# A change to a kernel

A Trainium2 kernel in raw Bass. Each change is traced through the code before it is run; then its result is given, and at the end why.

## The inputs

From the reference program:

~~~python
kernel_name = 'mk_seq_postln_d4_jaxref_r8_6eb67b'
~~~

The reference program's inputs, by name, type and shape:

~~~text
L0_attn_x: float32 [16, 256, 128]
L0_attn_Wq: float32 [128, 128]
L0_attn_bq: float32 [128]
L0_attn_Wk: float32 [128, 128]
L0_attn_bk: float32 [128]
L0_attn_Wv: float32 [128, 128]
L0_attn_bv: float32 [128]
L0_attn_Wo: float32 [128, 128]
L0_attn_bo: float32 [128]
L0_ffn_router_w: float32 [128, 8]
L0_ffn_w1: float32 [8, 128, 512]
L0_ffn_b1: float32 [8, 512]
L0_ffn_w2: float32 [8, 512, 128]
L0_ffn_b2: float32 [8, 128]
L1_attn_W: float32 [384, 128]
L1_attn_b: float32 [384]
L1_ffn_W_r: float32 [128, 128]
L1_ffn_W_k: float32 [128, 128]
L1_ffn_W_v: float32 [128, 128]
L1_ffn_mu_r: float32 [128]
L1_ffn_mu_k: float32 [128]
L2_attn_Wq: float32 [128, 128]
L2_attn_Wk: float32 [128, 128]
L2_attn_Wv: float32 [128, 128]
L2_attn_Wo: float32 [128, 128]
L2_ffn_W_r: float32 [128, 128]
L2_ffn_W_k: float32 [128, 128]
L2_ffn_W_v: float32 [128, 128]
L2_ffn_mu_r: float32 [128]
L2_ffn_mu_k: float32 [128]
L3_attn_W_q: float32 [128, 64]
L3_attn_W_k: float32 [128, 64]
L3_attn_W_v: float32 [128, 64]
L3_attn_W_o: float32 [64, 128]
L3_ffn_gate_w: float32 [16, 128]
L3_ffn_w1: float32 [16, 128, 512]
L3_ffn_w2: float32 [16, 512, 128]
~~~

## The kernel

This version passes the check below. Parts that the changes do not touch are left out, as marked.

~~~python
from contextlib import ExitStack
import numpy as np
import concourse.bass as bass
from concourse import mybir
P = 128
D = 128
SEQS = 16
S = 256
TILES = SEQS * S // P
HEADS = 16
DH = D // HEADS
SLOTS = 4
# ... lines 13 to 21 left out
HIDE = -1e30
# ... lines 23 to 37 left out
        self.n, self.slot, self.least, self.turn = n, slot, least, turn
    def back(self, k):
        return self.n - (k if isinstance(self.n, int) else min(k, self.least))
def sweep(eng, lags, step, n=SEQS, lead=0):
    def peeled(s):
        step(lambda k: Seq(s - k, (s - k) % SLOTS, s - k, (s - k) // SLOTS) if 0 <= s - k < n else None)
    first = lags - 1 + lead
# ... lines 45 to 66 left out
def wait(eng, sem, n):
    if isinstance(n, int) and n <= 0:
        return
    eng.wait_ge(sem, n)
def wait_apart(eng, sem, n, passed):
    wait(eng, sem, n)
    eng.sem_inc(passed, 1)
def post_norm_stack(nc, x, mats, cols, rows, router0, pack0,
                    w_l3, wo_l3, gate, pack3, out):
    with ExitStack() as ctx:
        def sb(name, shape, dt=F32, at=ctx):
            return at.enter_context(nc.sbuf_tensor(name, shape, dt))
        def sem(name):
            return ctx.enter_context(nc.semaphore(name))
# ... lines 81 to 83 left out
        row1 = sb("row1", [1, len(ROWS) * D])
        rowb = sb("rowb", [P, len(ROWS), D])
        ident = sb("ident", [P, P])
# ... lines 87 to 94 stand in the diff
        xt = [sb(f"xt{i}", [P, 1 + S]) for i in range(SLOTS)]
        every = Norm(sb, sem, "")
        mixed = Norm(sb, sem, "_m")
        res, res_sb, ln_x = every.res, every.res_sb, every.ln_x
        zero_col = sb("zero_col", [P, 1])
# ... lines 100 to 111 left out
        base3 = sb("base3", [P, 2, E3])
        dump = sb("dump", [P, TILES])
        upto16 = sb("upto16", [P, P], BF16)
# ... lines 115 to 122 stand in the diff
        topi = [sb(f"topi{i}", [P, 2, 8], U32) for i in range(2)]
        topf = [sb(f"topf{i}", [P, 2, 8]) for i in range(2)]
        oh = [sb(f"oh{i}", [P, 2, 2, EM]) for i in range(2)]
# ... lines 126 to 132 left out
        place = [sb(f"place{i}", [P, 2, 2], U32) for i in range(SLOTS)]
        weight = sb("weight", [P, TILES, 2])
        sm = [sb(f"sm{i}", [P, 4, 2]) for i in range(2)]
# ... lines 136 to 156 stand in the diff
        p1 = psum("p1", [P, 512])
        pt = psum("pt", [P, 2, 512])
        pm = psum("pm", [P, 2, 512])
        po = psum("po", [P, 2, 512])
        passed = sem("passed")
        consts = sem("consts")
        consts_v = sem("consts_v")
# ... lines 164 to 178 left out
        stacked = [sem(f"stacked{i}") for i in range(SLOTS)]
        ms_ps = sem("ms_ps")
        ms_max = sem("ms_max")
        m_parts = sem("m_parts")
        mt_ps = sem("mt_ps")
        mt_sb = sem("mt_sb")
        mrows = [sem(f"mrows{i}") for i in range(SLOTS)]
        ts_ps = sem("ts_ps")
        e_sb = sem("e_sb")
# ... lines 188 to 193 left out
        ont_ps = sem("ont_ps")
        ont_sb = sem("ont_sb")
        y_ps = sem("y_ps")
# ... lines 197 to 208 stand in the diff
            return cv[:, COLS.index(name):COLS.index(name) + 1]
        def row(name):
            return rowb[:, ROWS.index(name), :]
        def load_x(sp, q, done, normed):
            if normed == "mixed":
                wait_apart(sp, mixed.ln_x, 2 * (q.n + 1), passed)
            else:
                if normed:
                    wait_apart(sp, ln_x, 2 * (normed - SEQS + q.n + 1), passed)
# ... lines 218 to 221 left out
            wait_apart(sp, xt_ps, done + q.back(3), passed)
            sp.dma_start(xs[q.slot][:, :, 0:D], xg[:, bass.ds(2 * q.n, 2), :]).then_inc(x_loaded[q.slot], 16)
        def transpose_x(pe, q, done):
            pe.wait_ge(x_loaded[q.slot], 16 * (done // SLOTS + q.turn + 1))
            pe.transpose(p0[:, 0:P], xs[q.slot][:, 0, 0:D], ident[:, :])
            pe.transpose(p0[:, P:S], xs[q.slot][:, 1, 0:D], ident[:, :]).then_inc(xt_ps, 1)
        def copy_xt(act, q, done):
            act.wait_ge(xt_ps, done + q.n + 1)
            nc.scalar.copy(xt[q.slot][:, 1:1 + S], p0[:, 0:S]).then_inc(xt_sb, 1)
        def norm_stats(dve, q, done, of=None):
            of = of or every
            dve.wait_ge(of.res_sb, done + q.n + 1)
            for t in range(2):
                nc.vector.bn_stats(of.st[q.slot][:, t, :], of.res[q.slot][:, t, :]).then_inc(of.ln_st, 1)
            for t in range(2):
                wait_apart(dve, of.ln_st, 2 * (done + q.n) + 1 + t, passed)
                nc.vector.bn_aggr(of.mv[q.slot][:, t, :], of.st[q.slot][:, t, :]).then_inc(of.ln_mv, 1)
        def norm_rstd(pool, q, done, of=None):
            of = of or every
            wait_apart(pool, of.ln_mv, 2 * (done + q.n + 1), passed)
            nc.gpsimd.tensor_scalar(of.ve[q.slot][:, :, :], of.mv[q.slot][:, :, 1:2], EPS, None,
                                    ALU.add).then_inc(of.ln_ve, 1)
            pool.wait_ge(of.ln_ve, done + q.n + 1)
            nc.gpsimd.tensor_tensor(of.rstd[q.slot][:, :, :], of.ve[q.slot][:, :, :],
                                    half[:, :].unsqueeze(2), ALU.pow).then_inc(of.ln_rs, 1)
        def norm_apply(dve, q, done, of=None):
            of = of or every
            dve.wait_ge(of.ln_rs, done + q.n + 1)
            for t in range(2):
                nc.vector.tensor_scalar(xg[:, bass.ds(2 * q.n + t, 1), :], of.res[q.slot][:, t:t + 1, :],
                                        of.mv[q.slot][:, t, 0:1], of.rstd[q.slot][:, t, :],
                                        ALU.subtract, ALU.mult).then_inc(of.ln_x, 1)
        M0 = 1
        T0 = 4
        V0 = T0 + 1
        def heads_sync(sp, a, g, n, routed):
            def step(at):
                if (q := at(0)):
# ... lines 260 to 276 stand in the diff
                    for c in range(2):
                        sp.dma_start(xr[q.slot][:, c, :, 0:D], xg[:, bass.ds(2 * q.n, 2), :]
# ... lines 279 to 322 stand in the diff
                pe.wait_ge(v_sb, 2 * (a + q.n + 1))
                if j == 0:
                    wait(pe, o_sb, a + q.n)
                lo = kt * P if causal else 0
                for i in range(4):
                    c0 = (b % 2) * S
                    last = pe.matmul(po[32 * i:32 * i + 32, b // 2, c0 + lo:c0 + S],
                                     va[q.slot][:, kt, 4 * b + i, :], ex[j % 2][:, i, lo:S],
                                     start=(kt == 0), stop=(kt == 1))
                last.then_inc(pv_ps, 1)
            def between(at, j, u):
# ... lines 334 to 352 left out
                if (j, u) == (1, 1) and (q := at(3)):
                    if at(0):
                        pe.wait_ge(xt_sb, g + at(0).n + 1)
# ... lines 356 to 364 stand in the diff
                    for t in range(2):
                        last = pe.matmul(p0[:, t * P:t * P + P], xt[q.slot][:, 1 + t * P:1 + t * P + P],
                                         mat(f"v{layer}"), start=True, stop=True)
                    last.then_inc(v_ps, 1)
                if routed and (j, u) == (3, 0) and (q := at(6)):
# ... lines 370 to 377 left out
                    pe.wait_ge(xr_loaded[q.slot], 32 * (q.turn + 1))
                    for t in range(2):
                        last = pe.transpose(p0[:, t * P:t * P + P], xr[q.slot][:, 0, t, 0:D], ident[:, :])
                    last.then_inc(xrt_ps, 1)
                if routed and (j, u) == (4, 1):
                    if (q := at(7)):
                        if at(6):
                            pe.wait_ge(xrt_sb, at(6).n + 1)
                        ranks_tensor(pe, q, 0, E0, p0[:, S:S + 2 * E0])
# ... lines 387 to 397 left out
                if j == 6 and (q := at(4)):
# ... lines 399 to 413 left out
                    for b in range(4):
                        last = pe.transpose((p0, p1)[u][:, b * P:b * P + P], ob[:, b, u * P:u * P + P], ident[:, :])
                    if u == 1:
                        last.then_inc(ot_ps, 1)
                if (j, u) == (7, 1) and (q := at(4)):
                    pe.wait_ge(o_nrm, 2 * (a + q.n + 1))
                    for t in range(2):
                        last = pe.transpose(p0[:, t * P:t * P + P], on[q.slot % 2][:, t, :], ident[:, :])
                    last.then_inc(ont_ps, 1)
# ... lines 423 to 432 stand in the diff
            sweep(pe, 9 if routed else 6, step)
        def n_of(layer):
            return 0 if layer == 0 else 3 * SEQS
        def heads_scalar(act, a, g, causal, routed):
            def exps(q, j):
                wait(act, pv_ps, 8 * (a + q.n) + j - 1)
# ... lines 439 to 445 stand in the diff
                for j in range(8):
                    if j == V0 and (q := at(4)):
                        act.wait_ge(pv_ps, 8 * (a + q.n + 1))
                        wait(act, ot_ps, a + q.n)
                        nc.scalar.copy(ob[:, :, :], po[:, :, :].rearrange("p a (b k) -> p (a b) k", k=S)
                                       ).then_inc(o_sb, 1)
                    if (q := at(3) if j >= T0 else at(4)):
                        exps(q, (j - T0) % 8)
                    if j == 0 and (q := at(0)):
                        copy_xt(act, q, g)
# ... lines 456 to 462 stand in the diff
                        if (old := at(2)):
                            act.wait_ge(stacked[old.slot], SPLITS * (a // SLOTS + old.turn + 1))
                        nc.scalar.copy(parts[q.slot % 2][:, 0, :, :], qk[q.slot % 2][:, :, :]).then_inc(parts_act, 1)
                    if j == 3 and (q := at(0)):
                        act.wait_ge(parts_pool, 2 * (a + q.n) + 1)
                        nc.scalar.copy(parts[q.slot % 2][:, 1, :, :], rem[q.slot % 2][:, :, :]).then_inc(parts_act, 1)
                    if j == 7 and (q := at(4)):
                        act.wait_ge(ont_ps, a + q.n + 1)
                        wait(act, y_ps, a + q.back(1))
                        nc.scalar.copy(ont[q.slot % 2][:, :], p0[:, 0:S]).then_inc(ont_sb, 1)
                    if routed and j == 3 and (q := at(6)):
                        act.wait_ge(xrt_ps, q.n + 1)
                        wait(act, lg_ps, q.back(1))
                        nc.scalar.copy(xrt[q.slot % 2][:, :], p0[:, 0:S]).then_inc(xrt_sb, 1)
# ... lines 477 to 479 left out
        def heads_vector(dve, a, n, causal, layer, routed):
            def row_max(q, j):
                b, qt = j // 2, j % 2
                if j == 0:
                    wait(dve, m_parts, 4 * (a + q.back(1)))
# ... lines 485 to 491 stand in the diff
                s = q.slot % 2
# ... lines 493 to 507 stand in the diff
                    if (q := at(2) if j >= M0 else at(3)):
                        row_max(q, (j - M0) % 8)
# ... lines 510 to 520 left out
                    if j == M0 - 1 and (q := at(3)):
# ... lines 522 to 524 left out
                    if j == 1 and (q := at(0)):
                        dve.wait_ge(qk_ps, a + q.n + 1)
                        wait(dve, parts_pool, 2 * (a + q.back(1)))
                        c = float(DH) ** -0.5
# ... lines 529 to 537 left out
                    if j == 2 and (q := at(1)):
                        dve.wait_ge(v_ps, a + q.n + 1)
                        for t in range(2):
                            v = p0[:, t * P:t * P + P].rearrange("p (h d) -> p h d", h=HEADS)
                            dst = va[q.slot][:, t, :, 0:DH]
# ... lines 543 to 545 left out
                            else:
                                nc.vector.tensor_copy(dst, v).then_inc(v_sb, 1)
                    if j == 2 and (q := at(5)):
                        norm_apply(dve, q, n)
                    if j == 6 and (q := at(4)):
                        dve.wait_ge(ot_ps, a + q.n + 1)
                        for t, bank in ((0, p0), (1, p1)):
                            o = bank[:, :].rearrange("p (h d) -> p h d", d=32)
                            r = rc[q.slot % 2][:, t, :]
                            if layer == 2:
                                nc.vector.tensor_scalar(r.unsqueeze(2), o[:, :, DH:DH + 1], 1e-12, None,
# ... lines 557 to 559 left out
                            else:
                                nc.vector.reciprocal(r.unsqueeze(2), o[:, :, DH:DH + 1]).then_inc(o_rc2, 1)
                        for t, bank in ((0, p0), (1, p1)):
                            dve.wait_ge(o_rc2, 2 * (a + q.n) + t + 1)
                            o = bank[:, :].rearrange("p (h d) -> p h d", d=32)
                            nc.vector.tensor_tensor(on[q.slot % 2][:, t, :].rearrange("p (h d) -> p h d", h=HEADS),
                                                    o[:, :, 0:DH],
                                                    rc[q.slot % 2][:, t, :].unsqueeze(2).to_broadcast([P, HEADS, DH]),
                                                    ALU.mult).then_inc(o_nrm, 1)
                    if routed:
# ... lines 570 to 573 left out
                        if j >= 3 and (q := at(7)):
                            put(dve, q, 0, E0, 2, base0, p0[:, S:S + 2 * E0], j - 3)
                        if j < 2 and (q := at(8)):
# ... lines 577 to 587 stand in the diff
                if routed and (q := at(8)):
                    wait_apart(pool, place_sb, q.n + 1, passed)
                    number(pool, q, 0, xr[q.slot][:, :, :, D:D + 1])
                    scatter(pool, q, 0, xr[q.slot][:, 0], xs0)
                if (q := at(0)):
                    s = q.slot % 2
                    pool.wait_ge(parts_act, 2 * (a + q.n) + 1)
                    nc.gpsimd.tensor_tensor(rem[s][:, :, :], qk[s][:, :, :], parts[s][:, 0, :, :],
                                            ALU.subtract).then_inc(parts_pool, 1)
                    pool.wait_ge(parts_act, 2 * (a + q.n + 1))
                    nc.gpsimd.tensor_tensor(parts[s][:, 2, :, :], rem[s][:, :, :], parts[s][:, 1, :, :],
# ... lines 599 to 624 left out
        def single_tensor(pe, g, n):
            def step(at):
# ... lines 627 to 647 left out
                if (q := at(0)):
# ... lines 649 to 652 left out
                    pe.matmul(p1[:, S:2 * S], mat("k1"), xq, start=True, stop=True).then_inc(kq_ps, 1)
# ... lines 654 to 679 left out
        def single_vector(dve, n):
            def step(at):
# ... lines 682 to 699 left out
                if (q := at(0)):
# ... lines 701 to 703 left out
                    nc.vector.tensor_tensor(v1[s][:, :, :], pt0[:, 0:S].rearrange("p (t d) -> p t d", t=2),
                                            row("bv1").unsqueeze(1).to_broadcast([P, 2, D]), ALU.add).then_inc(v1_sb, 1)
# ... lines 706 to 824 left out
        def linear_tensor(pe, g, n):
            def step(at):
# ... lines 827 to 832 left out
                if (q := at(2)):
# ... lines 834 to 836 left out
                    k0, k1 = tok[q.slot][:, 0, 1, :], tok[q.slot][:, 1, 1, :]
                    pe.matmul(po0[:, 0:LD], am[s][:, 0, :], k0, start=True, stop=True)
                    pe.matmul(po0[:, LD:2 * LD], am[s][:, 1, :], k0, start=True, stop=False)
                    pe.matmul(po0[:, LD:2 * LD], am[s][:, 2, :], k1, start=False, stop=True).then_inc(o3_ps, 1)
                if (q := at(1)):
# ... lines 842 to 849 left out
                    k0, k1 = tok[q.slot][:, 0, 1, :], tok[q.slot][:, 1, 1, :]
                    pe.matmul(pm0[:, 0:LD], upto[:, 0, :], k0, start=True, stop=True)
                    pe.matmul(pm0[:, LD:2 * LD], upto[:, 1, :], k0, start=True, stop=False)
                    pe.matmul(pm0[:, LD:2 * LD], upto[:, 0, :], k1, start=False, stop=True).then_inc(z3_ps, 1)
                if (q := at(2)):
# ... lines 855 to 857 left out
                    pe.transpose(po1[:, 0:P], o3[q.slot % 2][:, :, :].rearrange("p t d -> p (t d)"),
                                 ident[:, :]).then_inc(ot3_ps, 1)
                if (q := at(0)):
# ... lines 861 to 866 left out
                    pe.matmul(p0[0:LD, S:2 * S], wl[:, 2, :], xq, start=True, stop=True).then_inc(t3_ps, 1)
# ... lines 868 to 881 left out
        def linear_scalar(act, g):
            def step(at):
# ... lines 884 to 886 left out
                if (q := at(2)):
                    act.wait_ge(ot3_ps, q.n + 1)
                    wait(act, y3_ps, q.back(1))
                    nc.scalar.copy(ot3[q.slot % 2][:, :], po1[:, 0:P]).then_inc(ot3_sb, 1)
                if (q := at(0)):
# ... lines 892 to 894 left out
                    nc.scalar.copy(vt3[s][:, :], p0[0:LD, S:2 * S]).then_inc(vt3_sb, 1)
# ... lines 896 to 901 left out
        def linear_vector(dve, n):
            def step(at):
# ... lines 904 to 910 left out
                if (q := at(1)):
                    s = q.slot % 2
                    dve.wait_ge(a3_ps, q.n + 1)
                    nc.vector.tensor_tensor(am[s][:, 0:2, :], pt1[:, 0:S].rearrange("p (a b) -> p a b", a=2),
                                            upto[:, :, :], ALU.mult).then_inc(am_sb, 1)
# ... lines 916 to 1030 left out
        def put(dve, q, a, E, choices, base, bank, part):
# ... lines 1032 to 1076 left out
            else:
# ... lines 1078 to 1092 left out
                elif part == 4:
                    dve.wait_ge(pl_sb, k + 1)
                    nc.vector.tensor_scalar(keep, pl[s][:, 0, :], float(CAP3), None, ALU.is_le).then_inc(wt_sb, 1)
# ... lines 1096 to 1105 left out
                elif part == 7:
                    dve.wait_ge(wt_sb, w0 + 7)
                    wait(dve, scattered[q.slot], 64 * (SEQS // SLOTS) + 32 * q.turn)
# ... lines 1109 to 1121 left out
        def ranks_tensor(pe, q, a, E, bank):
# ... lines 1123 to 1130 left out
            pe.matmul(bank[:, E:2 * E], ones16[:, :], before, start=False, stop=True).then_inc(rank_ps, 1)
# ... lines 1132 to 1136 left out
        def number(pool, q, a, ids):
            nc.gpsimd.tensor_scalar(ids, ids, float(SLOTS * S), None, ALU.add).then_inc(numbered, 1)
            wait_apart(pool, numbered, a + q.n + 1, passed)
# ... lines 1140 to 1145 left out
        def route_pool(pool, a, rows):
            def step(at):
                if (q := at(2)):
                    wait_apart(pool, place_sb, a + q.n + 1, passed)
# ... lines 1150 to 1169 left out
        def list_tensor(pe):
            pe.wait_ge(seen_sb, SEQS + 1)
            pe.wait_ge(lg_sb, SEQS)
            pe.matmul(p1[:, 0:E0], ones16[:, :], seen[0][:, 0:E0], start=True, stop=True).then_inc(count_ps, 1)
# ... lines 1174 to 1200 left out
        def list_sync(sp):
            sp.wait_ge(list_sb, 1)
            for e in range(E0):
                c = sp.value_load(count_i[0:1, e:e + 1], min_val=0, max_val=CAP0)
                sp.dma_start(xs0[bass.ds(c + e * ROOM0, S), :].rearrange("(p r) d -> p (r d)", p=P),
                             zt[:, 0:2 * RW]).then_inc(tails, 16)
# ... lines 1207 to 1222 left out
        def experts_sync(sp, a, first):
# ... lines 1224 to 1234 left out
            for s in scattered:
                sp.wait_ge(s, 64 * SEQS // SLOTS if first else (64 + 32) * SEQS // SLOTS)
            if first:
                sp.wait_ge(tails, 16 * E0)
            sp.wait_ge(zeroed, 16 if first else 32)
            def step(at):
                if (q := at(1)) and (first or not (isinstance(q.n, int) and q.n < SLOTS)):
                    e = sp.value_load(g_exp[0:1, bass.ds(q.n, 1)], min_val=0, max_val=E0 - 1) if first else q.n
                    wait_apart(sp, yt_sb, a + q.back(3), passed)
                    load_weights(q.slot, e)
                if (q := at(0)):
# ... lines 1246 to 1249 left out
                    wait_apart(sp, to_row_sb, a + q.back(3), passed)
# ... lines 1251 to 1256 left out
        def experts_tensor(pe, a, T, n):
            hb = [pt0, pt1, pm0, pm1]
            def step(at):
                if (q := at(0)):
                    wait(pe, xet_sb, a + q.n)
                    pe.wait_ge(rows_in_sb[q.slot], 16 * (NG // SLOTS) + 32 * (q.turn + 1) if a else 16 * (q.turn + 1))
# ... lines 1263 to 1265 left out
                if (q := at(1)):
                    pe.wait_ge(xet_sb, a + q.n + 1)
                    pe.wait_ge(weights_in[q.slot], 16 * (a // SLOTS + q.turn + 1))
# ... lines 1269 to 1297 left out
        def experts_vector(dve, a, T, n, biased):
# ... lines 1299 to 1301 left out
            def step(at):
                if (q := at(0)):
                    dve.wait_ge(xet_ps, a + q.n + 1)
                    wait(dve, he_ps, 4 * (a + q.back(1)))
                    nc.vector.tensor_copy(xet[q.slot % 2][:, 0:T], p0[:, 0:T]).then_inc(xet_sb, 1)
                if (q := at(2)):
# ... lines 1308 to 1314 left out
                    wait(dve, grp_out[q.slot], outs + 16 * k * q.turn)
# ... lines 1316 to 1319 left out
                if (q := at(3)):
                    dve.wait_ge(ye_ps, a + q.n + 1)
                    wait(dve, grp_out[q.slot], outs + 16 * k * q.turn)
# ... lines 1323 to 1334 left out
        def experts_pool(pool, a, T, n, rows):
            if a:
                pool.wait_ge(zeroed, 48)
            def step(at):
                if (q := at(3)):
                    pool.wait_ge(to_row_sb, a + q.n + 1)
                    wait_apart(pool, ye_sb, a + q.n + 1, passed)
# ... lines 1342 to 1346 left out
        def combine_sync(sp, a, choices, rows, outs_done, lags, then):
            for s in grp_out:
                sp.wait_ge(s, outs_done)
            def step(at):
                if (q := at(0)):
                    wait_apart(sp, mixed.res_sb, a + q.back(3), passed)
# ... lines 1353 to 1365 left out
        def combine_vector(dve, a, choices, got, then=None):
            def step(at):
# ... lines 1368 to 1375 left out
                if (q := at(2)):
                    dve.wait_ge(wrow_sb, a + q.n + 1)
                    dve.wait_ge(gathered[q.slot], got // SLOTS + 16 * choices * (q.turn + 1))
                    src = xg[:, bass.ds(2 * q.n, 2), :]
                    if choices == 2:
# ... lines 1381 to 1385 left out
                        src = part[q.slot % 2][:, :, :]
                    for t in range(2):
                        last = nc.vector.scalar_tensor_tensor(mixed.res[q.slot][:, t:t + 1, :],
                                                              yr[q.slot][:, t, choices - 1:choices, :],
                                                              wrow[q.slot][:, t, choices - 1:choices],
                                                              src[:, t:t + 1, :], ALU.mult, ALU.add)
# ... lines 1392 to 1402 left out
        def load_x_combined(sp, g):
            def then(at):
                if (q := at(4)):
# ... lines 1406 to 1412 stand in the diff
            sp.dma_start(xg[:, 0:2 * FIRST, :], x[0:2 * FIRST].rearrange("t p d -> p t d")).then_inc(x_first, 16)
            sp.dma_start(wm[:, :, :], mats.rearrange("p (m d) -> p m d", d=D)).then_inc(w_in, 16)
            sp.dma_start(cv[:, :], cols).then_inc(w_in, 16)
# ... lines 1416 to 1423 left out
            sp.wait_ge(consts, CONSTS)
            sp.dma_start(xs0[E0 * ROOM0:E0 * ROOM0 + 8 * S, :].rearrange("(e p r) d -> p e (r d)", p=P, e=8),
                         zt[:, 0:2 * RW].unsqueeze(1).to_broadcast([P, 8, 2 * RW])).then_inc(zeroed, 16)
            list_sync(sp)
            experts_sync(sp, 0, True)
            sp.dma_start(xs3[0:E3 * CAP3, :].rearrange("n d -> (n d)").rearrange("(e p k) -> p e k", p=P, e=E3),
                         zt[:, :].unsqueeze(1).to_broadcast([P, E3, CAP3 * RW // P])).then_inc(zeroed, 16)
            sp.dma_start(yd3[SPARE:SPARE + SEQS * S, :].rearrange("n d -> (n d)").rearrange("(e p k) -> p e k", p=P, e=SEQS),
                         zt[:, 0:2 * D].unsqueeze(1).to_broadcast([P, SEQS, 2 * D])).then_inc(zeroed, 16)
# ... lines 1433 to 1441 left out
        def _(pe):
            pe.wait_ge(w_in, W_IN)
            pe.wait_ge(consts, CONSTS)
            pe.wait_ge(consts_v, CONSTS_V)
            pe.matmul(po0[:, 0:3 * D], ones[0:1, :], row1[:, :], start=True, stop=True).then_inc(rows_ps, 1)
# ... lines 1447 to 1469 left out
        def _(dve):
            for i in range(SLOTS):
# ... lines 1472 to 1479 stand in the diff
            dve.wait_ge(rows_ps, 1)
            for i in range(len(ROWS)):
                nc.vector.tensor_copy(rowb[:, i, :], po0[:, i * D:i * D + D]).then_inc(rows_sb, 1)
            dve.wait_ge(rows_sb, len(ROWS))
            dve.wait_ge(consts_v, CONSTS_V)
# ... lines 1485 to 1497 left out
            experts_vector(dve, NG, CAP3, E3, False)
            combine_vector(dve, N, 1, 32 * N)
# ... lines 1500 to 1509 stand in the diff
                                pattern=[[-1, P]], channel_multiplier=1).then_inc(consts, 1)
# ... lines 1511 to 1520 stand in the diff
            g.iota(dump[:, :], [[P, TILES]], base=DUMP, channel_multiplier=1, **ig).then_inc(consts, 1)
            g.iota(base0[:, :, :], [[0, 2], [ROOM0, E0]], base=-1, channel_multiplier=0, **ig).then_inc(consts, 1)
            g.iota(base3[:, :, :], [[0, 2], [CAP3, E3]], base=-1, channel_multiplier=0, **ig).then_inc(consts, 1)
# ... lines 1524 to 1526 left out
            pool.wait_ge(cleared, CLEARED + 2 * SLOTS)
            for i in range(SLOTS):
                g.iota(xr[i][:, :, :, D:D + 1], [[SEQS * S, 2], [P, 2], [0, 1]], base=SPARE + (i - SLOTS) * S,
                       channel_multiplier=1, **ig).then_inc(consts, 1)
                g.iota(xs[i][:, :, D:D + 1], [[P, 2], [0, 1]], base=SPARE + (i - SLOTS) * S,
                       channel_multiplier=1, **ig).then_inc(consts, 1)
            g.iota(spare[:, :, :], [[4 * P, SLOTS], [P, 4]], base=0, channel_multiplier=1, **ig).then_inc(consts, 1)
            pool.wait_ge(consts, CONSTS + 2 * SLOTS + 1)
# ... lines 1535 to 1592 left out
~~~

## The check

Each version is built for the chip and then run in the instruction-level simulator with its race detector on. The run must end, and the outputs must be finite and agree with the reference within bounds. A version can fail by a data race, a semaphore race, a deadlock, NaN or inf, wrong values, a read of memory that it has not written, or a refusal by the build. The simulator fills memory that was never written with NaN and refuses most reads of bytes that still belong to an earlier tile.

## Change 1, to the kernel above

~~~diff
--- before.py
+++ after.py
@@ -87,8 +87,9 @@
         ident16 = sb("ident16", [P, P], BF16)
         ones = sb("ones", [P, P])
         upto = sb("upto", [P, 2, P])
-        hide_k = sb("hide_k", [P, P], BF16)
-        hide_q = sb("hide_q", [P, P], BF16)
+        half_id = sb("half_id", [P, 2, P], BF16)
+        hide_k = sb("hide_k", [P, 2, P], BF16)
+        hide_q = sb("hide_q", [P, 2, P], BF16)
         half = sb("half", [P, 2])
         omu = sb("omu", [P, 4])
         xs = [sb(f"xs{i}", [P, 2, RW]) for i in range(SLOTS)]
@@ -115,8 +116,8 @@
         ones16 = sb("ones16", [P, P], BF16)
         zt = sb("zt", [P, CAP3 * RW // P])
         spare = sb("spare", [P, SLOTS, 4])
-        STACK, MAX_AT = 48, 96
-        ks = [sb(f"ks{i}", [MAX_AT + 3, HEADS, S], BF16) for i in range(SLOTS)]
+        STACK, HALF, HP = 48, P // 2, HEADS // 2
+        ks = [sb(f"ks{i}", [P, HP, S], BF16) for i in range(SLOTS)]
         va = [sb(f"va{i}", [P, 2, HEADS, 32]) for i in range(SLOTS)]
         lg = [sb(f"lg{i}", [P, 2, EM]) for i in range(2)]
         top = [sb(f"top{i}", [P, 2, 8]) for i in range(2)]
@@ -136,21 +137,22 @@
         gs = [sb(f"gs{i}", [P, 2, EM]) for i in range(2)]
         run = [sb(f"run{i}", [P, EM]) for i in range(2)]
         with ExitStack() as mem:
-            qs = [sb(f"qs{i}", [MAX_AT + 3, HEADS, S], BF16, mem) for i in range(SLOTS)]
+            qs = [sb(f"qs{i}", [P, HP, S], BF16, mem) for i in range(SLOTS)]
             ex = [sb(f"ex{i}", [P, 4, S], F32, mem) for i in range(2)]
             qk = [sb(f"qk{i}", [P, 2, S], F32, mem) for i in range(2)]
             rem = [sb(f"rem{i}", [P, 2, S], F32, mem) for i in range(2)]
             parts = [sb(f"parts{i}", [P, 3, 2, S], BF16, mem) for i in range(2)]
-            mx = [sb(f"mx{i}", [P, 2, HEADS], F32, mem) for i in range(2)]
-            mr = [sb(f"mr{i}", [P, 2, HEADS], F32, mem) for i in range(2)]
-            mp = [sb(f"mp{i}", [P, 2, 3, HEADS], BF16, mem) for i in range(2)]
-            mt = [sb(f"mt{i}", [96, P], BF16, mem) for i in range(2)]
+            mx = [sb(f"mx{i}", [P, 2, 2, HP], F32, mem) for i in range(2)]
+            mr = [sb(f"mr{i}", [P, 2, 2, HP], F32, mem) for i in range(2)]
+            mp = [sb(f"mp{i}", [P, 2, 2, 3, HP], BF16, mem) for i in range(2)]
+            mt = [sb(f"mt{i}", [STACK, S], BF16, mem) for i in range(2)]
             ob = sb("ob", [P, 4, S], F32, mem)
             rc = [sb(f"rc{i}", [P, 2, HEADS], F32, mem) for i in range(2)]
             on = [sb(f"on{i}", [P, 2, D], F32, mem) for i in range(2)]
             ont = [sb(f"ont{i}", [P, S], F32, mem) for i in range(2)]
             xb = [sb(f"xb{i}", [P, 2, D], F32, mem) for i in range(SLOTS)]
-        PAIRS = [(0, 0), (1, 0), (2, 0), (0, 1), (1, 1), (0, 2)]
+        PRODUCTS = 6
+        scr = nc.dram_tensor("scr", (SLOTS, 2, PRODUCTS, P, S), BF16).ap()
         def psum(name, shape, dt=F32):
             return ctx.enter_context(nc.psum_tensor(name, shape, dt))
         p0 = psum("p0", [P, 512])
@@ -197,12 +199,12 @@
         xb_sb = sem("xb_sb")
         W_IN = 16 * 8
         FIRST = 2
-        CONSTS = 11
+        CONSTS = 21
         cleared = sem("cleared")
         xr_loaded = [sem(f"xr_loaded{i}") for i in range(SLOTS)]
         xrt_ps, xrt_sb = sem("xrt_ps"), sem("xrt_sb")
-        stack_zero = sem("stack_zero")
-        SPLITS = 16 * 2 * len(PAIRS)
+        to_scr = sem("to_scr")
+        SPLITS = 16 * 4
         def mat(name):
             return wm[:, MATS.index(name), :]
         def col(name):
@@ -260,17 +262,28 @@
                     load_x(sp, q, g, n)
                 if (q := at(4)):
                     sp.wait_ge(mt_sb, a + q.n + 1)
-                    for t in range(2):
-                        sp.dma_start(qs[q.slot][MAX_AT:MAX_AT + 3, :, t * P:t * P + P],
-                                     mt[q.slot % 2][STACK * t:STACK * t + STACK, :]).then_inc(mrows[q.slot], 16)
+                    for of_pair in range(2):
+                        r = HALF * of_pair + STACK
+                        sp.dma_start(qs[q.slot][r:r + 3, :, :],
+                                     mt[q.slot % 2][3 * HP * of_pair:3 * HP * (of_pair + 1), :]).then_inc(mrows[q.slot], 16)
                 if (q := at(1)):
                     wait_apart(sp, parts_pool, 2 * (a + q.n + 1), passed)
+                    if a == 0:
+                        sp.wait_ge(consts_v, CONSTS_V)
+                    s = q.slot % 2
+                    for c, n_c in ((0, 3), (3, 2), (5, 1)):
+                        sp.dma_start(scr[q.slot, 0, c:c + n_c].rearrange("c p k -> p c k"), parts[s][:, 0:n_c, 0, :]
+                                     ).then_inc(to_scr, 16)
+                        sp.dma_start(scr[q.slot, 1, c:c + n_c].rearrange("c p k -> p c k"),
+                                     parts[s][:, 3 - n_c:4 - n_c, 1, :].to_broadcast([P, n_c, S])).then_inc(to_scr, 16)
+                    wait_apart(sp, to_scr, 16 * PRODUCTS * (a + q.n + 1), passed)
                     wait_apart(sp, ts_ps, 16 * (a + q.back(3)), passed)
-                    sp.wait_ge(stack_zero, SLOTS * (2 if a == 0 else 3))
-                    for r, of in enumerate(PAIRS):
-                        for i, stack in enumerate((qs, ks)):
-                            sp.dma_start(stack[q.slot][r * DH:r * DH + DH, :, :].rearrange("r h k -> r (h k)"),
-                                         parts[q.slot % 2][:, of[i], i, :]).then_inc(stacked[q.slot], 16)
+                    for i, stack in enumerate((qs, ks)):
+                        src = scr[q.slot, i].rearrange("c (d h g) k -> (c d) h g k", h=HP, g=2)
+                        for of_pair in range(2):
+                            r = HALF * of_pair
+                            sp.dma_start(stack[q.slot][r:r + STACK, :, :], src[:, :, of_pair, :]
+                                         ).then_inc(stacked[q.slot], 16)
                 if routed and (q := at(6)):
                     wait_apart(sp, ln_x, 2 * (n + q.n + 1), passed)
                     wait_apart(sp, scattered[q.slot], 64 * q.turn, passed)
@@ -279,44 +292,65 @@
                                      ).then_inc(xr_loaded[q.slot], 16)
             sweep(sp, 7, step, lead=SLOTS if routed else 0)
         def heads_tensor(pe, a, g, causal, layer, routed):
-            def scores_t(q, j, u):
-                b, kt = j // 2, j % 2
-                pe.wait_ge(stacked[q.slot], SPLITS * (a // SLOTS + q.turn + 1))
-                pe.wait_ge(mrows[q.slot], 32 * (a // SLOTS + q.turn + 1))
-                wait(pe, e_sb, 16 * (a + q.n) + 2 * j + u - 1)
-                for i in (2 * u, 2 * u + 1):
-                    h = 4 * b + i
-                    dst = pt[:, i // 2, (i % 2) * S:(i % 2) * S + S]
-                    lhs = ks[q.slot][:, h, kt * P:kt * P + P]
-                    rhs = qs[q.slot][:, h, :]
-                    if not causal:
-                        last = pe.matmul(dst, lhs, rhs, start=True, stop=True)
-                        continue
-                    d0 = kt * P
-                    pe.matmul(dst[:, d0:d0 + P], ident16[:, :], hide_k[:, :], start=True, stop=False)
-                    last = pe.matmul(dst[:, d0:d0 + P], lhs, rhs[:, d0:d0 + P], start=False, stop=True)
-                    if kt == 0:
-                        last = pe.matmul(dst[:, P:S], lhs, rhs[:, P:S], start=True, stop=True)
-                last.then_inc(ts_ps, 1)
-            def scores_m(q, j, u):
-                b, qt = j // 2, j % 2
-                if j == 0:
-                    pe.wait_ge(stacked[q.slot], SPLITS * (a // SLOTS + q.turn + 1))
-                wait(pe, ms_max, 16 * (a + q.n) + 2 * j + u - 1)
-                for i in (2 * u, 2 * u + 1):
-                    h = 4 * b + i
-                    dst = pm[:, i // 2, (i % 2) * S:(i % 2) * S + S]
-                    lhs = qs[q.slot][0:MAX_AT, h, qt * P:qt * P + P]
-                    rhs = ks[q.slot][0:MAX_AT, h, :]
-                    if not causal:
-                        last = pe.matmul(dst, lhs, rhs, start=True, stop=True)
-                        continue
-                    d0 = qt * P
-                    if qt == 1:
-                        pe.matmul(dst[:, 0:P], lhs, rhs[:, 0:P], start=True, stop=True)
-                    pe.matmul(dst[:, d0:d0 + P], ident16[:, :], hide_q[:, :], start=True, stop=False)
-                    last = pe.matmul(dst[:, d0:d0 + P], lhs, rhs[:, d0:d0 + P], start=False, stop=True)
-                last.then_inc(ms_ps, 1)
+            def half(stack, q, g, k, at_head):
+                return stack[q.slot][HALF * g:HALF * g + k, at_head, :]
+            def scores(qt, jt, qm, jm, u):
+                gm, gt = u, 1 - u
+                mine, theirs = pm[:, u, :], pt[:, u, :]
+                bm, qtile = jm // 2, jm % 2
+                bt, ktile = jt // 2, jt % 2
+                if qt:
+                    pe.wait_ge(stacked[qt.slot], SPLITS * (a // SLOTS + qt.turn + 1))
+                    pe.wait_ge(mrows[qt.slot], 32 * (a // SLOTS + qt.turn + 1))
+                    wait(pe, e_sb, 16 * (a + qt.n) + 2 * jt + u - 1)
+                if qm:
+                    if jm == 0:
+                        pe.wait_ge(stacked[qm.slot], SPLITS * (a // SLOTS + qm.turn + 1))
+                    wait(pe, ms_max, 16 * (a + qm.n) + 2 * jm + u - 1)
+                if causal:
+                    at_q, at_k = qtile * P, ktile * P
+                    rows_m, rows_t = slice(HALF * gm, HALF * gm + HALF), slice(HALF * gt, HALF * gt + HALF)
+                    for first in (True, False):
+                        lo = 0 if first else HALF
+                        if qm:
+                            dst = mine.rearrange("p (e k) -> p e k", k=S)[:, :, at_q + lo:at_q + P]
+                            pe.matmul(dst, half_id[rows_m, lo // HALF, :],
+                                      hide_q[rows_m, lo // HALF:lo // HALF + 1, lo:P].to_broadcast([HALF, 2, P - lo]),
+                                      start=first, stop=False)
+                        if qt:
+                            dst = theirs.rearrange("p (e k) -> p e k", k=S)[:, :, at_k:at_k + P - lo]
+                            pe.matmul(dst, half_id[rows_t, 1 - lo // HALF, :],
+                                      hide_k[rows_t, 1 - lo // HALF:2 - lo // HALF, 0:P - lo].to_broadcast([HALF, 2, P - lo]),
+                                      start=first, stop=False)
+                for e in range(2):
+                    if qm:
+                        keys = half(ks, qm, gm, STACK, 2 * bm + e)
+                        queries = half(qs, qm, gm, STACK, 2 * bm + e)[:, qtile * P:qtile * P + P]
+                        k0, k1 = (qtile * P, qtile * P + P) if causal else (0, S)
+                        last_m = pe.matmul(mine[:, e * S + k0:e * S + k1], queries, keys[:, k0:k1],
+                                           start=not causal, stop=e == 1 or not causal)
+                    if qt:
+                        keys = half(ks, qt, gt, STACK + 3, 2 * bt + e)[:, ktile * P:ktile * P + P]
+                        queries = half(qs, qt, gt, STACK + 3, 2 * bt + e)
+                        k0, k1 = (ktile * P, ktile * P + P) if causal else (0, S)
+                        last_t = pe.matmul(theirs[:, e * S + k0:e * S + k1], keys, queries[:, k0:k1],
+                                           start=not causal, stop=e == 1 or not causal)
+                if causal:
+                    for e in range(2):
+                        if qm and qtile == 1:
+                            keys = half(ks, qm, gm, STACK, 2 * bm + e)
+                            queries = half(qs, qm, gm, STACK, 2 * bm + e)
+                            last_m = pe.matmul(mine[:, e * S:e * S + P], queries[:, P:S], keys[:, 0:P],
+                                               start=True, stop=True)
+                        if qt and ktile == 0:
+                            keys = half(ks, qt, gt, STACK + 3, 2 * bt + e)
+                            queries = half(qs, qt, gt, STACK + 3, 2 * bt + e)
+                            last_t = pe.matmul(theirs[:, e * S + P:e * S + S], keys[:, 0:P], queries[:, P:S],
+                                               start=True, stop=True)
+                if qm:
+                    last_m.then_inc(ms_ps, 1)
+                if qt:
+                    last_t.then_inc(ts_ps, 1)
             def times_v(q, j):
                 b, kt = j // 2, j % 2
                 pe.wait_ge(e_sb, 16 * (a + q.n) + 2 * j + 2)
@@ -356,9 +390,11 @@
                     elif at(2):
                         pe.wait_ge(v_sb, 2 * (a + at(2).n + 1))
                     wait_apart(pe, m_parts, 4 * (a + q.n + 1), passed)
-                    pe.transpose(p0[0:96, S:2 * S].bitcast(BF16)[:, 0:P],
-                                 mp[q.slot % 2][:, :, :, :].rearrange("p t c h -> p (t c h)"),
-                                 ident16[:, :]).then_inc(mt_ps, 1)
+                    for t in range(2):
+                        last = pe.transpose(p0[0:STACK, S:2 * S].bitcast(BF16)[:, t * P:t * P + P],
+                                            mp[q.slot % 2][:, t, :, :, :].rearrange("p g c h -> p (g c h)"),
+                                            ident16[:, :])
+                    last.then_inc(mt_ps, 1)
                 if (j, u) == (2, 0) and (q := at(1)):
                     if at(3):
                         pe.wait_ge(mt_sb, a + at(3).n + 1)
@@ -423,10 +459,7 @@
             def step(at):
                 for j in range(8):
                     for u in range(2):
-                        if (q := at(3) if j >= T0 else at(4)):
-                            scores_t(q, (j - T0) % 8, u)
-                        if (q := at(2) if j >= M0 else at(3)):
-                            scores_m(q, (j - M0) % 8, u)
+                        scores(at(3) if j >= T0 else at(4), (j - T0) % 8, at(2) if j >= M0 else at(3), (j - M0) % 8, u)
                         between(at, j, u)
                     if (q := at(3) if j >= V0 else at(4)):
                         times_v(q, (j - V0) % 8)
@@ -439,7 +472,7 @@
                 lo = P if causal and j % 2 else 0
                 for u in range(2):
                     act.wait_ge(ts_ps, 16 * (a + q.n) + 2 * j + u + 1)
-                    nc.scalar.activation(ex[j % 2][:, 2 * u:2 * u + 2, lo:S],
+                    nc.scalar.activation(ex[j % 2][:, :, :].rearrange("p (e g) k -> p g e k", g=2)[:, 1 - u, :, lo:S],
                                          pt[:, u, :].rearrange("p (b k) -> p b k", k=S)[:, :, lo:S],
                                          ACT.Exp).then_inc(e_sb, 1)
             def step(at):
@@ -456,7 +489,7 @@
                     if j == 1 and (q := at(3)):
                         act.wait_ge(mt_ps, a + q.n + 1)
                         wait(act, ts_ps, 16 * (a + q.back(1)))
-                        nc.scalar.copy(mt[q.slot % 2][:, :], p0[0:96, S:2 * S].bitcast(BF16)[:, 0:P]
+                        nc.scalar.copy(mt[q.slot % 2][:, :], p0[0:STACK, S:2 * S].bitcast(BF16)[:, 0:S]
                                        ).then_inc(mt_sb, 1)
                     if j == 2 and (q := at(0)):
                         act.wait_ge(qk_sb, 2 * (a + q.n + 1))
@@ -485,7 +518,7 @@
                 hi = P if causal and qt == 0 else S
                 for u in range(2):
                     dve.wait_ge(ms_ps, 16 * (a + q.n) + 2 * j + u + 1)
-                    nc.vector.tensor_reduce(mx[q.slot % 2][:, qt, 4 * b + 2 * u:4 * b + 2 * u + 2],
+                    nc.vector.tensor_reduce(mx[q.slot % 2][:, qt, u, 2 * b:2 * b + 2],
                                             pm[:, u, :].rearrange("p (b k) -> p b k", k=S)[:, :, 0:hi],
                                             AX.X, ALU.max).then_inc(ms_max, 1)
             def split_max(q):
@@ -493,15 +526,15 @@
                 k = 4 * (a + q.n)
                 dve.wait_ge(ms_max, 16 * (a + q.n + 1))
                 wait(dve, mt_ps, a + q.back(1))
-                nc.vector.tensor_scalar(mp[s][:, :, 0, :], mx[s][:, :, :], -1.0, None,
+                nc.vector.tensor_scalar(mp[s][:, :, :, 0, :], mx[s][:, :, :, :], -1.0, None,
                                         ALU.mult).then_inc(m_parts, 1)
                 dve.wait_ge(m_parts, k + 1)
-                nc.vector.scalar_tensor_tensor(mr[s][:, :, :], mx[s][:, :, :], -1.0, mp[s][:, :, 0, :],
+                nc.vector.scalar_tensor_tensor(mr[s][:, :, :, :], mx[s][:, :, :, :], -1.0, mp[s][:, :, :, 0, :],
                                                ALU.mult, ALU.subtract).then_inc(m_parts, 1)
                 dve.wait_ge(m_parts, k + 2)
-                nc.vector.tensor_copy(mp[s][:, :, 1, :], mr[s][:, :, :]).then_inc(m_parts, 1)
+                nc.vector.tensor_copy(mp[s][:, :, :, 1, :], mr[s][:, :, :, :]).then_inc(m_parts, 1)
                 dve.wait_ge(m_parts, k + 3)
-                nc.vector.tensor_tensor(mp[s][:, :, 2, :], mr[s][:, :, :], mp[s][:, :, 1, :],
+                nc.vector.tensor_tensor(mp[s][:, :, :, 2, :], mr[s][:, :, :, :], mp[s][:, :, :, 1, :],
                                         ALU.subtract).then_inc(m_parts, 1)
             def step(at):
                 for j in range(8):
@@ -577,11 +610,6 @@
                             put(dve, q, 0, E0, 2, base0, p0[:, S:S + 2 * E0], j + 5)
             sweep(dve, 9 if routed else 6, step, lead=SLOTS if routed else 0)
         def heads_pool(pool, a, n, layer, routed):
-            for i in range(SLOTS):
-                stacks = (qs, ks) if a == 0 else (qs,)
-                for stack in stacks:
-                    nc.gpsimd.memset(stack[i][0:MAX_AT, :, :].rearrange("p h k -> p (h k)").bitcast(F32),
-                                     0.0).then_inc(stack_zero, 1)
             def step(at):
                 if (q := at(5)):
                     norm_rstd(pool, q, n)
@@ -1406,7 +1434,7 @@
                     load_x(sp, q, g, "mixed")
             combine_sync(sp, 0, 2, yd0, OUTS0, 5, then)
         N = SEQS
-        CONSTS_V = 4 * SLOTS + 1
+        CONSTS_V = 5 * SLOTS + 1
         block = ctx.enter_context(nc.Block())
         @block.sync
         def _(sp):
@@ -1472,8 +1500,9 @@
                 nc.vector.memset(va[i][:, :, :, DH:DH + 1], 1.0).then_inc(consts_v, 1)
                 nc.vector.memset(va[i][:, :, :, DH + 1:], 0.0).then_inc(consts_v, 1)
                 nc.vector.memset(xt[i][:, 0:1], 0.0).then_inc(consts_v, 1)
-                nc.vector.memset(ks[i][MAX_AT:MAX_AT + 3, :, :].rearrange("p h k -> p (h k)").bitcast(F32),
-                                 float(np.uint32(0x3F803F80).view(np.float32))).then_inc(consts_v, 1)
+                for g in range(2):
+                    nc.vector.memset(ks[i][HALF * g + 32:HALF * g + HALF, :, :].rearrange("p h k -> p (h k)").bitcast(F32),
+                                     float(np.uint32(0x3F803F80).view(np.float32))).then_inc(consts_v, 1)
             dve.wait_ge(w_in, W_IN)
             nc.vector.tensor_scalar(omu[:, :], cv[:, COLS.index("mr1"):COLS.index("mr1") + 4], -1.0, 1.0,
                                     ALU.mult, ALU.add).then_inc(consts_v, 1)
@@ -1500,10 +1529,10 @@
         @block.gpsimd
         def _(pool):
             g = nc.gpsimd
-            for t, v in ((ident, 0.0), (ones, 1.0), (upto, 1.0), (hide_k, 0.0), (hide_q, 0.0), (half, -0.5),
-                         (zt, 0.0), (zero_col, 0.0), (ones16, 1.0), (upto16, 1.0), (ident16, 0.0)):
+            for t, v in ((ident, 0.0), (ones, 1.0), (upto, 1.0), (hide_k, 0.0), (hide_q, HIDE), (half, -0.5),
+                         (zt, 0.0), (zero_col, 0.0), (half_id, 0.0), (ones16, 1.0), (upto16, 1.0), (ident16, 0.0)):
                 g.memset(t[tuple([slice(None)] * len(t.shape))], v).then_inc(cleared, 1)
-            CLEARED = 11
+            CLEARED = 12
             pool.wait_ge(cleared, CLEARED)
             for t in (ident, ident16):
                 g.affine_select(out=t[:, :], in_=t[:, :], compare_op=ALU.not_equal, fill=1.0, base=0,
@@ -1511,10 +1540,19 @@
             for t in (upto[:, 0, :], upto16[:, :]):
                 g.affine_select(out=t, in_=t, compare_op=ALU.is_ge, fill=0.0, base=0,
                                 pattern=[[1, P]], channel_multiplier=-1).then_inc(consts, 1)
-            g.affine_select(out=hide_k[:, :], in_=hide_k[:, :], compare_op=ALU.is_ge, fill=HIDE, base=0,
-                            pattern=[[1, P]], channel_multiplier=-1).then_inc(consts, 1)
-            g.affine_select(out=hide_q[:, :], in_=hide_q[:, :], compare_op=ALU.is_ge, fill=HIDE, base=0,
-                            pattern=[[-1, P]], channel_multiplier=1).then_inc(consts, 1)
+            for r in range(2):
+                for p_at in (0, HALF):
+                    g.affine_select(out=half_id[:, r, HALF * r:HALF * r + HALF],
+                                    in_=half_id[:, r, HALF * r:HALF * r + HALF], compare_op=ALU.not_equal,
+                                    fill=1.0, base=-p_at, pattern=[[-1, HALF]], channel_multiplier=1).then_inc(consts, 1)
+            for rows_of, p_at in ((slice(0, P), HALF), (slice(0, HALF), 0)):
+                for r in range(2):
+                    g.affine_select(out=hide_k[rows_of, r, :], in_=hide_k[rows_of, r, :], compare_op=ALU.is_ge,
+                                    fill=HIDE, base=p_at - HALF * r, pattern=[[1, P]], channel_multiplier=-1
+                                    ).then_inc(consts, 1)
+                    g.affine_select(out=hide_q[rows_of, r, :], in_=hide_q[rows_of, r, :], compare_op=ALU.is_ge,
+                                    fill=0.0, base=p_at - HALF * r - 1, pattern=[[1, P]], channel_multiplier=-1
+                                    ).then_inc(consts, 1)
             ig = {"allow_small_or_imprecise_dtypes": True}
             g.iota(iota_e[:, :], [[1, EM]], base=0, channel_multiplier=0, **ig).then_inc(consts, 1)
             g.iota(iota_g[:, :], [[1, NG]], base=0, channel_multiplier=0, **ig).then_inc(consts, 1)
~~~

### Trace

1. Hunks in order.
- Constants: `half_id` is new; `hide_k` and `hide_q` become [P,2,P].
- `ks` and `qs` become [P,8,S]; `mx`, `mr`, `mp`, `mt` are reshaped; DRAM `scr` is new.
- `CONSTS` 11→21, `SPLITS`=64, `to_scr` replaces `stack_zero`.
- SP: `mrows` DMAs go to rows 48:51 and 112:115; 6 DMAs write `scr`, 4 DMAs fill the stacks.
- PE: `scores` merges both score kinds over `pm` and `pt`, with K=48, 51 or 64; two transposes go into `p0[0:48, S:]`.
- ACT: `ex` head order and the `mt` copy. DVE: `mx` index and 4-D `split_max`.
- Pool: stack memsets removed. `CONSTS_V` becomes 5*SLOTS+1, with new `ks` memsets.
- Pool constants: 12 memsets, then affine_selects for `half_id`, `hide_k` and `hide_q`.

2. Counts. The memset tuple has 12 entries, and `CLEARED = 12`. `consts` gets 2 (ident) + 2 (upto) + 4 (`half_id`) + 8 (hide) + 5 iotas = 21. `consts_v` gets per slot 2 for `va`, 1 for `xt` and 2 for `ks`, which is 20, plus `omu` for 21 = 5*4+1. All agree.

3. The `scr` contents. For c=0, n_c=3 the q side writes pieces 0,1,2 and the k side writes index 3-3=0 three times. For c=3 they are 0,1 and 1,1. For c=5 they are 0 and 2. These are the six old `PAIRS`. Six DMAs add 96 = `16 * PRODUCTS`, and SP waits for 96*(a+n+1), which only full completion of all of them meets. The view `(c d) h g k` merges: the c stride 128*S equals 8 times the d stride 16*S. Partition d*16+2h+g reaches half g, column h, so head 2h+g sits there. `stacked` gets 4*16=64 = `SPLITS`.

4. Can SP overwrite `scr[slot]` for sequence n while the stack DMAs of n-4 still read it? The `ts_ps` wait comes after the writes. At that iteration at(1)=n and at(4)=n-3, and the earlier `sp.wait_ge(mt_sb, a + q.n + 1)` requires the maxima of n-3. PE is past the scores of n-4 by then, and those waited on `stacked`. For n=4 this is mt_sb of sequence 1, so sequence 0 is covered. Closed. `parts` reuse is held by ACT's wait on the full `stacked` count of at(2), and SP issues those DMAs only after `to_scr`.

5. Rows never written. The scores read rows 0:48 or 0:51 of each half. `ks` rows 48:51 hold ones from the memset of rows 32:64 and 96:128. Rows 32:48 are overwritten by DMA only after SP's `consts_v` wait at a=0. `qs` rows 48:51 come from `mrows`, two DMAs, 32 per use. No old zero row is read. The removed `stack_zero` wait leaves SP held at a>0 by `parts_pool`, whose chain goes through Pool, ACT, DVE and PE of that layer. No unordered reuse appears in the printed lines.

6. Max path. `pm[:, u]` holds heads 4b+2e+u, and `mx[:, qt, u, 2b:2b+2]` stores them by g and pair. The transpose of `mp[:, t]` gives 48 rows in (g c h) order, and 24 rows per g go to `[3, 8, S]`. The two bf16 outputs start at columns 0 and 128, aligned. The mt copy reads 256 bf16, which is what was written. The 4-D DVE operands match in shape.

7. Exp path. `pt[:, u]` holds g=1-u, and the `ex` view `(e g)` at 1-u places head 2e+g for `times_v`. The order is right.

8. Causal accumulation. For queries, r=0 writes `at_q..at_q+128` with start=True for both e. Then r=1 adds columns 64..127, where `half_id` r=1 selects output rows 64..127. Keys use r=1 first over 128 columns, then r=0 over 64. The score matmuls accumulate with start=False, and the start=True pieces for the other half tile follow in the same bank afterwards. The Trainium skill's PSUM page says start clears bits over the bank and not data, so the finished sums stay.

9. Row tiles. `pm[u]` is written only from half u and `pt[u]` only from half 1-u, hide matmuls included. Two row tiles never share a bank inside `scores`. Waits: PE at (j,u) needs ms_max 2*jm+u-1 and e_sb 2*jt+u-1, the previous use of that bank. For jm=3, u=0 that is 5 maxima, from DVE's row_max of the previous j. DVE reaches it without this score, so merging the waits closes no cycle.

10. Pool constants, values. With p_at=64 over all partitions, `hide_k` r=0 keeps x >= p-64; the second pass over rows 0:64 keeps x >= p. The second kept region lies inside the first, so the final values are right. `hide_q` behaves alike. `half_id` gets ones at p=x, then at p=x+64, in the same 64-column region.

11. Pool constants, order. Are these in-place passes ordered? For r=0, `affine_select(out=half_id[:, 0, 0:64], in_=half_id[:, 0, 0:64], ...)` runs with p_at=0. The next instruction has p_at=64 and reads and rewrites the same [128,64] bytes. Each only does `.then_inc(consts, 1)`, and no `pool.wait_ge(consts, ...)` stands between them. The rows 0:64 of `hide_k[:, r]` and `hide_q[:, r]` are likewise written by the P-row pass and read by the HALF-row pass with no wait. The previous version's in-place selects touched each tensor once, after `pool.wait_ge(cleared, CLEARED)`.

12. Does Pool queue order close this? The GPSIMD page of the Trainium skill says completion does not hold back the next Pool instruction, and that each core begins N+1 once its own share of N is done. Its stale-read warning concerns partitions of a different core; here each core rereads its own partitions, so silicon may come out right. That page gives no completed-write guarantee for the own-core case. The kernel itself puts `pool.wait_ge(of.ln_ve, done + q.n + 1)` between two Pool ops on the same partitions, and DVE waits on `m_parts` likewise, so dependent accesses are ordered by semaphore. The new pairs have none, and PE's wait on `consts` 21 only follows them.

13. The forecast is that the arithmetic, counts and DRAM handoff hold. The fault met first is the unordered read-after-write and write-after-write on `half_id`, then on the hide tensors, at the start of every run. The remaining doubt is whether the detector accepts own-core Pool order.

Verdict before the run: it fails with a data race (chance of passing: 30 in 100).

### Result

The version failed with a data race.

~~~text
RaceCondition: Single-core race (core 0)
READ(half_id) without proper synchronization with prior op WRITE(half_id) which is Pool instruction #22, but this READ is only synchronized with Pool instructions through #16.
Prior Instruction I-20413 :  PL TensorScalarAffineSelect out=[dt.bfloat16@half_id_set:[[256, 128], [1, 64]]] in=[R[Pool_val_1065353216_20414], dt.bfloat16@half_id_set:[[256, 128], [1, 64]]] base=0 pattern=[[-1, 64]] channel_multiplier=1 compare_op=AluOpType.not_equal fill_value=nan  update:S[consts]++1
Current Instruction I-20416 :  PL TensorScalarAffineSelect out=[dt.bfloat16@half_id_set:[[256, 128], [1, 64]]] in=[R[Pool_val_1065353216_20417], dt.bfloat16@half_id_set:[[256, 128], [1, 64]]] base=-64 pattern=[[-1, 64]] channel_multiplier=1 compare_op=AluOpType.not_equal fill_value=nan  update:S[consts]++1
~~~

## Trying a fix

Step 11 found this fault. The message's two `half_id` selects, `base=0` (Pool #22) and `base=-64`, are its two r=0 passes; Pool had waited only through #16. Ordering both passes on `consts` cures it, and the same missing wait on `hide_k` and `hide_q` is mended too.

~~~diff
--- before.py
+++ after.py
@@ -1541,10 +1541,14 @@
                 g.affine_select(out=t, in_=t, compare_op=ALU.is_ge, fill=0.0, base=0,
                                 pattern=[[1, P]], channel_multiplier=-1).then_inc(consts, 1)
-            for r in range(2):
-                for p_at in (0, HALF):
+            for p_at in (0, HALF):
+                if p_at == HALF:
+                    pool.wait_ge(consts, 6)
+                for r in range(2):
                     g.affine_select(out=half_id[:, r, HALF * r:HALF * r + HALF],
                                     in_=half_id[:, r, HALF * r:HALF * r + HALF], compare_op=ALU.not_equal,
                                     fill=1.0, base=-p_at, pattern=[[-1, HALF]], channel_multiplier=1).then_inc(consts, 1)
             for rows_of, p_at in ((slice(0, P), HALF), (slice(0, HALF), 0)):
+                if p_at == 0:
+                    pool.wait_ge(consts, 12)
                 for r in range(2):
                     g.affine_select(out=hide_k[rows_of, r, :], in_=hide_k[rows_of, r, :], compare_op=ALU.is_ge,
~~~

Ident and upto selects give 4 increments, the first `half_id` pass makes 6, its second 8, and the first hide pass 12. Each wait counts every increment issued so far, so it is satisfiable and fully ordered, and the total stays 21. The remaining risk is a fault hidden behind this early stop, such as reuse of `qs` memory without `stack_zero`, or the bank-wide accumulation groups. The traced arithmetic holds, so passing is favoured. Chance of passing: 72 in 100.

The patched version passed the check.

The pass confirms that ordering the passes removes the reported race and that the counts are met; the patched version was not run on a chip. The patch cures the fault with real waits. It gives up only overlap among Pool's constant selects, since each wait also covers selects on other tensors. The wait before the second hide passes was not tested alone, so its need is not proven. The printed lines show no further place to mend.

## Why change 1 failed

The deciding rule is the check's: a Pool read of bytes that Pool wrote needs a wait or an explicit drain. Before the change one select per region followed the `cleared` wait. The Trainium skill's GPSIMD page warns of stale reads across different cores. Both passes start at partition 0, so each core rereads its own partitions, and whether its write has landed is not settled here. Harm on a chip is unclear and not run.

The trace in hindsight. Step 11 decided it, by naming the two passes over the same bytes and the missing Pool wait on `consts`. The counts of steps 2 and 3 hold on a recount: 12, 21, 21, 96 and 64. Step 4 says too much where it puts PE past the scores of n-4. In the iteration that finishes the maxima of n-3 at j=0, PE still runs `scores` for `at(4)`, which is n-4, with `jt` from 4 to 7. The maximum scores of n-4 are surely done. They waited on the full `stacked` count, so the step's conclusion about `scr` holds.

The result settles step 13's doubt: the detector does not accept Pool queue order for own-core accesses. The hide pairs of step 11 are likely the same fault, though the run stopped before them; the patched version puts a wait between those passes too. Its pass agrees, in the simulator, with steps 3 to 9, including step 5's reuse across layers, part of which lies in left-out lines.

To carry over. When a constant built by one in-place Pool select becomes several in-place selects over the same bytes, check for a wait that covers the earlier select, or an explicit drain, between them. A later consumer's wait on the total does not order the passes among themselves.
